# A change to a kernel

A Trainium2 kernel in raw Bass. Each change is traced through the code before it is run; then its result is given, and at the end why.

## The inputs

The reference program's inputs, by name, type and shape:

~~~text
x: float32 [16, 256, 256]
ctx_1024: float32 [16, 77, 256]
L0_xattn_Wq: float32 [256, 256]
L0_xattn_bq: float32 [256]
L0_xattn_Wk: float32 [256, 256]
L0_xattn_bk: float32 [256]
L0_xattn_Wv: float32 [256, 256]
L0_xattn_bv: float32 [256]
L0_xattn_Wo: float32 [256, 256]
L0_xattn_bo: float32 [256]
L0_ffn_gate_w: float32 [8, 256]
L0_ffn_lb_bias: float32 [8]
L0_ffn_w1: float32 [8, 256, 256]
L0_ffn_w2: float32 [8, 256, 256]
L0_ffn_cfc: float32 [256, 256]
L0_ffn_cproj: float32 [256, 256]
~~~

## The kernel

This version passes the check below. Parts that the changes do not touch are left out, as marked.

~~~python
from contextlib import ExitStack
import concourse.bass as bass
import numpy as np
from concourse import mybir
F32 = mybir.dt.float32
BF16 = mybir.dt.bfloat16
I32 = mybir.dt.int32
U32 = mybir.dt.uint32
ALU = mybir.AluOpType
ACT = mybir.ActivationFunctionType
AX = mybir.AxisListType
P = 128
NK = 77
NH = 16
DH = 16
D = 256
KC = D // P
T = 2
TOK = T * P
E = 8
SW = 80
ROUNDS = 4
SPARE = 18
BANK = 512
SB = 3
ORDER = (8, 0, 1, 2, 3, 4, 5, 6, 7)
EXPERTS = E + 1
LN_EPS = 1e-5
class Signal:
    def __init__(self, sem, per):
# ... lines 31 to 37 stand in the diff
    sw_dram = nc.dram_tensor("sw_scratch", [E, TOK], F32, kind="Internal").ap()
    with ExitStack() as stack:
        def sb(name, shape, dt=F32):
            return stack.enter_context(nc.sbuf_tensor(name, shape, dt))
# ... lines 42 to 44 left out
        def sig(name, per=1):
            signals.append(Signal(stack.enter_context(nc.semaphore(name)), per))
            return signals[-1]
# ... lines 48 to 57 left out
        ident = sb("ident", [P, P])
# ... lines 59 to 62 left out
        ones = sb("ones", [P, 1])
        half_pow, neg_half_pow = sb("half_pow", [P, T * E]), sb("neg_half_pow", [P, T])
        x_sb = sb("x_sb", [P, 2, T, D])
        ctx_sb = sb("ctx_sb", [NK, D])
# ... lines 67 to 69 left out
        v_pad = sb("v_pad", [NK, 2, NH, 2 * DH])
# ... lines 71 to 75 left out
        S = sb("S", [P, 2, T, NH, NK])
        top8 = sb("top8", [P, T, NH, 8])
        csum = sb("csum", [P, T, NH * 8])
# ... lines 79 to 89 stand in the diff
        attnT = sb("attnT", [NK, T, NH, P])
        OT = sb("OT", [P, KC, TOK])
# ... lines 92 to 99 left out
        first, chosen = sb("first", [P, T, E]), sb("chosen", [P, T, E])
        sigm, wsel = sb("sigm", [P, T, E]), sb("wsel", [P, T, E])
# ... lines 102 to 108 stand in the diff
        s_ps = ps("s_ps", [P, SB, BANK])
        h_ps = ps("h_ps", [P, 2, KC, TOK])
# ... lines 111 to 114 left out
        x_loaded = [plain(f"x_loaded_{p}") for p in range(2)]
        ctx_loaded = sig("ctx_loaded", 16)
        sw_stored, sw_spread, out_stored = sig("sw_stored", 16), sig("sw_spread", 16), sig("out_stored", 16)
        ctxT_done, ctxT_taken = sig("ctxT_done"), sig("ctxT_taken")
        k_done, k_taken = sig("k_done"), sig("k_taken")
        v_done, v_taken = sig("v_done"), sig("v_taken", 2)
        xT_done, xT_taken = sig("xT_done", T), sig("xT_taken", T)
        q_done, q_taken = sig("q_done", KC), sig("q_taken", KC)
        o_done, o_taken = sig("o_done", T), sig("o_taken", T)
# ... lines 124 to 142 stand in the diff
        f_rstd_ready, x1n_ready = sig("f_rstd_ready"), sig("x1n_ready", T)
        gate_chain, w_ready, sw_ready = sig("gate_chain", 10), sig("w_ready"), sig("sw_ready")
        l1_done, gated, hid_ready, l2_done = (sig(n, EXPERTS) for n in ("l1_done", "gated", "hid_ready", "l2_done"))
# ... lines 146 to 148 left out
        def rt(r, t):
            return r * T + t + 1
# ... lines 151 to 154 left out
        waits_stood = {e: plain(f"waits_stood_{n}") for n, e in
                       (("dve", mybir.EngineType.DVE), ("sp", mybir.EngineType.SP))}
        def stand(eng):
# ... lines 158 to 174 stand in the diff
                sp.wait_ge(ctxT_done.sem, ctxT_done.at(b - 1))
                stand(sp)
                sp.dma_start(ctx_sb[:], ctx_in[b]).then_inc(ctx_loaded.sem, 16)
                sp.wait_ge(xn_ready.sem, xn_ready.at(b - 2))
                stand(sp)
# ... lines 180 to 227 stand in the diff
            pool.dma_start(w2_sb[:, 0:E], w2.rearrange("e (k p) n -> p e k n", p=P)).then_inc(w_ffn, 16)
            pool.dma_start(w2_sb[:, E], chunked(cproj)).then_inc(w_ffn, 16)
            pool.dma_start(gate_sb[:], chunked(gate_w)).then_inc(w_ffn, 16)
            pool.wait_ge(w_att, 16 * N_ATT_LOADS)
            pool.wait_ge(consts, N_CONSTS)
# ... lines 233 to 235 left out
            def new_keys(b):
                pool.wait_ge(k_taken.sem, k_taken.at(b))
                pool.wait_ge(s_done.sem, s_done.at(b - 1))
                pool.tensor_tensor(k_diag[:],
                                   kT[:].rearrange("p c (o k) -> p c o k", o=1).broadcast_to([P, KC, 8, NK]),
                                   head_of[:].rearrange("p (c h o) -> p c h o", c=1, o=1).broadcast_to([P, KC, 8, NK]),
                                   ALU.mult).then_inc(k_diag_ready.sem, 1)
            def new_residual(b, p):
                pool.wait_ge(x_loaded[p], x_loads(b))
                pool.wait_ge(x1_done.sem, x1_done.at(b - 2))
                pool.tensor_tensor(xb[:, p], x_sb[:, p],
                                   bo_sb[:].rearrange("p (o d) -> p o d", o=1).broadcast_to([P, T, D]),
# ... lines 248 to 294 stand in the diff
            for dst, src in ((ident, ident_in), (head_of, head_of_in), (iota, iota_in), (keep, keep_in),
                             (inv_k, inv_k_in), (bq_sb, bq), (bk_sb, bk)):
                act.dma_start(dst[:], src).then_inc(w_att, 16)
            act.dma_start(bv_sb[:], row(bv, NK)).then_inc(w_att, 16)
# ... lines 299 to 315 left out
            def new_turned(b):
                act.wait_ge(q_done.sem, q_done.at(b - 1))
                for t in range(T):
                    act.wait_ge(xT_done.sem, xT_done.at(b, t + 1))
                    act.activation(xnT[:, :, t * P:(t + 1) * P], pair(1 - t), ACT.Copy).then_inc(xT_taken.sem, 1)
# ... lines 321 to 326 left out
            def new_scores(b, p, t):
                act.wait_ge(s_done.sem, s_done.at(b, t + 1))
                act.wait_ge(attn_checked.sem, attn_checked.at(b - 2))
                flat = S[:, p, t].rearrange("p h k -> p (h k)")
                act.activation(flat[:, 0:12 * NK].rearrange("p (a n) -> p a n", a=2), s_ps[:, 0:2, 0:6 * NK],
# ... lines 332 to 351 stand in the diff
                    act.wait_ge(o_done.sem, o_done.at(m - 1, t + 1))
                    act.activation(attnT[:, t, 4 * i:4 * i + 4, :],
                                   s_ps[0:NK, n % SB, :].rearrange("p (h n) -> p h n", h=4),
                                   ACT.Copy).then_inc(aT_taken.sem, 1)
# ... lines 356 to 372 stand in the diff
            def old_square(f, i):
# ... lines 374 to 472 stand in the diff
            def new_queries(b):
                pe.wait_ge(xT_taken.sem, xT_taken.at(b))
                for c in range(KC):
                    for k in range(KC):
                        last = pe.matmul(m_ps[:, 1 - c, 0:TOK], wq_sb[:, k, c * P:(c + 1) * P], xnT[:, k, :],
                                         start=(k == 0), stop=(k == KC - 1))
                    last.then_inc(q_done.sem, 1)
            def new_scores(b, t):
                pe.wait_ge(q_taken.sem, q_taken.at(b))
                pe.wait_ge(k_diag_ready.sem, k_diag_ready.at(b))
                if t:
                    pe.wait_ge(s_taken.sem, s_taken.at(b, t))
                else:
                    pe.wait_ge(aT_taken.sem, aT_taken.at(b - 2))
                for c, h0, n, bank, col in ((0, 0, 6, 0, 0), (0, 6, 2, 1, 0), (1, 0, 4, 1, 2), (1, 4, 4, 2, 0)):
                    last = pe.matmul(s_ps[:, bank, col * NK:(col + n) * NK], qT[:, c, t * P:(t + 1) * P],
# ... lines 489 to 506 stand in the diff
                    for j in (0, 2, 1, 3):
                        h = 4 * i + j
                        c, quad = h // 8, h % 8 // 2
# ... lines 510 to 529 stand in the diff
                        last = pe.matmul(m_ps[:, 0, t * E:(t + 1) * E], x1nT[:, p, k, t * P:(t + 1) * P],
                                         gate_sb[:, k, :], start=(k == 0), stop=(k == KC - 1))
                last.then_inc(logits_done.sem, 1)
            def layer1(f, p, i):
                e = ORDER[i]
                pe.wait_ge(gated.sem, gated.at(f, i - 1))
                for c in range(KC):
                    for k in range(KC):
                        last = pe.matmul(h_ps[:, i % 2, c, :], w1_sb[:, e, k, c * P:(c + 1) * P], x1nT[:, p, k, :],
                                         start=(k == 0), stop=(k == KC - 1))
                last.then_inc(l1_done.sem, 1)
            def layer2(f, i):
                e = ORDER[i]
                pe.wait_ge(hid_ready.sem, hid_ready.at(f, i + 1))
                if i == 0:
                    pe.wait_ge(y_ready.sem, y_ready.at(f - 1))
                for t in range(T):
                    for c in range(KC):
                        last = pe.matmul(y_ps[:, t, :], hid[:, i % 2, c, t * P:(t + 1) * P], w2_sb[:, e, c, :],
# ... lines 549 to 601 stand in the diff
            dve.wait_ge(w_att, 16 * N_ATT_LOADS)
            dve.wait_ge(consts, N_CONSTS)
# ... lines 604 to 622 left out
            def new_values(b, p):
                dve.wait_ge(v_done.sem, v_done.at(b))
                dve.wait_ge(o_done.sem, o_done.at(b - 2))
                src = m_ps[0:NK, 0, 0:D].rearrange("p (a j d) -> p a j d", j=2, d=DH)
                bias = bv_sb[:].rearrange("p (a j d) -> p a j d", j=2, d=DH)
                for j in range(2):
                    dst = v_pad[:, p].rearrange("p (a j) d -> p a j d", j=2)[:, :, j, j * DH:(j + 1) * DH]
                    dve.tensor_tensor(dst, src[:, :, j, :], bias[:, :, j, :], ALU.add).then_inc(v_taken.sem, 1)
            def new_tau(b, p, t):
                dve.wait_ge(s_taken.sem, s_taken.at(b, t + 1))
                stand(dve)
                for h in range(NH):
                    last = dve.max(top8[:, t, h], S[:, p, t, h])
# ... lines 636 to 638 left out
                dve.tensor_tensor_scan(csum[:, t], keep[:], top, 0.0, ALU.mult, ALU.add).then_inc(top_chain.sem, 1)
                dve.wait_ge(top_chain.sem, top_chain.at(b, 3 * t + 2))
                dve.scalar_tensor_tensor(bounds[:, t], csum[:, t], -1.0, inv_k[:], ALU.add, ALU.mult
                                         ).then_inc(top_chain.sem, 1)
# ... lines 643 to 672 stand in the diff
            def mid_check(m, p):
                tau_m = flat(tau[:, p])
                dve.wait_ge(tau_ready.sem, tau_ready.at(m))
# ... lines 676 to 693 stand in the diff
                stand(dve)
# ... lines 695 to 704 stand in the diff
                with dve.Fori(0, SPARE) as s:
                    dve.tensor_tensor(all_r, all_s, tau_row, ALU.subtract).then_inc(spare_step, 1)
                    dve.wait_ge(spare_step, s * K + 1)
                    dve.tensor_scalar(all_r, all_r, 0.0, None, ALU.max).then_inc(spare_step, 1)
# ... lines 709 to 722 left out
                    dve.tensor_tensor(tau_m, tau_m, spare_f[:], ALU.add).then_inc(spare_step, 1)
                    dve.wait_ge(spare_step, s * K + 9)
                    stand(dve)
                dve.tensor_tensor(all_r, all_s, tau_row, ALU.subtract).then_inc(spare_step, 1)
                dve.wait_ge(spare_step, SPARE * K + 1)
# ... lines 728 to 734 stand in the diff
                    dve.tensor_tensor(x1[:, p, t], m_ps[:, t, 0:D], xb[:, p, t], ALU.add).then_inc(x1_done.sem, 1)
# ... lines 736 to 746 stand in the diff
                                  ALU.add).then_inc(gate_chain.sem, 1)
                dve.wait_ge(gate_chain.sem, gate_chain.at(m, 1))
                stand(dve)
                for t in range(T):
                    last = dve.max(best[:, t], biased[:, t])
# ... lines 752 to 773 left out
                dve.tensor_scalar(wsum[:], wsum[:], 1e-6, None, ALU.add).then_inc(gate_chain.sem, 1)
                dve.wait_ge(gate_chain.sem, gate_chain.at(m, 9))
                dve.reciprocal(wrec[:], wsum[:]).then_inc(gate_chain.sem, 1)
                dve.wait_ge(gate_chain.sem, gate_chain.at(m, 10))
                dve.wait_ge(sw_ready.sem, sw_ready.at(m - 1))
# ... lines 779 to 849 stand in the diff
    from concourse.bass_utils import run_bass_kernel_spmd
# ... lines 851 to 871 left out
~~~

## The check

Each version is built for the chip and then run in the instruction-level simulator with its race detector on. The run must end, and the outputs must be finite and agree with the reference within bounds. A version can fail by a data race, a semaphore race, a deadlock, NaN or inf, wrong values, a read of memory that it has not written, or a refusal by the build. The simulator fills memory that was never written with NaN and refuses most reads of bytes that still belong to an earlier tile.

## Change 1, to the kernel above

~~~diff
--- before.py
+++ after.py
@@ -31,7 +31,8 @@
         self.sem, self.per = sem, per
     def at(self, b, k=None):
         k = self.per if k is None else max(k, 0)
-        return (b + 1) * self.per + k
+        value = (b + 1) * self.per + k
+        return max(value, 0) if isinstance(value, int) else value
 def xattn_moe_kernel(nc, x, ctx_in, wq, wk, wv, wo, bq, bk, bv, bo, gate_w, lb_bias, w1, w2, cfc, cproj,
                      ident_in, head_of_in, iota_in, keep_in, inv_k_in, out):
     NB = x.shape[0]
@@ -79,11 +80,11 @@
         bounds = sb("bounds", [P, T, NH * 8])
         tau = sb("tau", [P, 2, T, NH])
         over = sb("over", [P, T, NH, NK])
-        R = sb("R", [P, 2, T, NH, NK])
+        attn = sb("attn", [P, T, NH, NK])
         signs = sb("signs", [P, T, NH, SW], BF16)
-        fold_a, fold_b = sb("fold_a", [P, T, NH, SW // 2], BF16), sb("fold_b", [P, T, NH, SW // 4], BF16)
-        fsum, csign = sb("fsum", [P, T, NH]), sb("csign", [P, T, NH])
-        den, rden, step = sb("den", [P, T, NH]), sb("rden", [P, T, NH]), sb("step", [P, T, NH])
+        fold_a, fold_b = sb("fold_a", [P, T, NH, SW // 2], BF16), sb("fold_b", [P, T * NH, SW // 4], BF16)
+        fsum, den = sb("fsum", [P, T * NH]), sb("den", [P, T * NH])
+        rden, step = sb("rden", [P, T * NH]), sb("step", [P, T * NH])
         spare_f, spare_n, spare_r = (sb(f"spare_{n}", [P, T * NH]) for n in "fnr")
         tol, late, late_any = sb("tol", [P, T * NH]), sb("late", [P, T * NH]), sb("late_any", [P, 1])
         late_count = sb("late_count", [1, 1], I32)
@@ -102,7 +103,7 @@
         wsum, wrec, wnorm = sb("wsum", [P, T]), sb("wrec", [P, T]), sb("wnorm", [P, T, E])
         sw = sb("sw", [P, T, E])
         swT = sb("swT", [E, TOK])
-        sw_all = sb("sw_all", [P, E + 1, TOK])
+        sw_all = sb("sw_all", [P, 2, E + 1, TOK])
         g = sb("g", [P, 2, KC, TOK])
         hid = sb("hid", [P, 2, KC, TOK])
         y = sb("y", [P, T, D])
@@ -124,19 +125,19 @@
         late_done, late_taken = sig("late_done"), sig("late_taken")
         wo_done, x1_done = sig("wo_done", T), sig("x1_done", T)
         x1T_done, x1T_taken = sig("x1T_done", T), sig("x1T_taken", T)
-        logits_done, logits_biased, logits_sigm = sig("logits_done"), sig("logits_biased"), sig("logits_sigm")
+        logits_done, logits_sigm = sig("logits_done"), sig("logits_sigm")
         swT_done, swT_taken = sig("swT_done"), sig("swT_taken")
         k_diag_ready = sig("k_diag_ready")
         s_done, s_taken = sig("s_done", T), sig("s_taken", T)
         veps_ready, rstd_ready, xn_ready = sig("veps_ready", T), sig("rstd_ready"), sig("xn_ready", T)
         ln_chain = sig("ln_chain", 2 * T)
         top_chain = sig("top_chain", 3 * T)
-        tau_first, tau_ready = sig("tau_first", T), sig("tau_ready", ROUNDS * T)
+        tau_first, tau_ready = sig("tau_first", T), sig("tau_ready", ROUNDS)
         over_ready = sig("over_ready", (ROUNDS + 1) * T)
         relu_done, sign_done = sig("relu_done", (ROUNDS + 1) * T), sig("sign_done", ROUNDS * T)
         f_summed, signs_folded = sig("f_summed", (ROUNDS + 1) * T), sig("signs_folded", ROUNDS * T)
-        newton_chain = sig("newton_chain", 5 * ROUNDS * T)
-        late_chain, late_known, attn_checked = sig("late_chain", 5), sig("late_known"), sig("attn_checked")
+        newton_chain = sig("newton_chain", 4 * ROUNDS)
+        late_chain, late_known, attn_checked = sig("late_chain", 4), sig("late_known"), sig("attn_checked")
         aT_done, aT_taken = sig("aT_done", 4 * T), sig("aT_taken", 4 * T)
         xb_ready = sig("xb_ready")
         f_chain, f_veps_ready = sig("f_chain", 2 * T), sig("f_veps_ready", T)
@@ -158,17 +159,20 @@
             eng.sem_inc(waits_stood[eng.engine], 1)
         block = stack.enter_context(nc.Block())
         N_ATT_LOADS = 4 + 10
-        N_CONSTS = 6
+        N_CONSTS = 7
         def turns(eng, turn, first=None):
-            turn(0, 0, new=True)
+            turn(0, 0, 1, new=True)
             if first is not None:
                 first()
-            turn(1, 1, new=True, mid=True)
-            with eng.Fori(2, NB, 2) as b:
-                turn(b, 0, new=True, mid=True, old=True)
-                turn(b + 1, 1, new=True, mid=True, old=True)
-            turn(NB, 0, mid=True, old=True)
-            turn(NB + 1, 1, old=True)
+            turn(1, 1, 0, new=True, mid=True)
+            turn(2, 0, 1, new=True, mid=True, late=True)
+            with eng.Fori(3, NB - 1, 2) as b:
+                turn(b, 1, 0, new=True, mid=True, late=True, old=True)
+                turn(b + 1, 0, 1, new=True, mid=True, late=True, old=True)
+            turn(NB - 1, 1, 0, new=True, mid=True, late=True, old=True)
+            turn(NB, 0, 1, mid=True, late=True, old=True)
+            turn(NB + 1, 1, 0, late=True, old=True)
+            turn(NB + 2, 0, 1, old=True)
         @block.sync
         def _(sp):
             def load(b, p):
@@ -180,48 +184,49 @@
                 sp.wait_ge(xb_ready.sem, xb_ready.at(b - 2))
                 stand(sp)
                 sp.dma_start(x_sb[:, p], x[b].rearrange("(t p) d -> p t d", p=P)).then_inc(x_loaded[p], 16)
-            def spread_weights(f):
+            def spread_weights(f, p):
                 sp.wait_ge(swT_taken.sem, swT_taken.at(f))
                 stand(sp)
                 sp.dma_start(sw_dram[:], swT[:]).then_inc(sw_stored.sem, 16)
                 sp.wait_ge(sw_stored.sem, sw_stored.at(f))
                 stand(sp)
-                sp.wait_ge(gated.sem, gated.at(f - 1))
+                sp.wait_ge(gated.sem, gated.at(f - 2))
                 stand(sp)
-                sp.dma_start(sw_all[:, 0:E, :],
+                sp.dma_start(sw_all[:, p, 0:E, :],
                              sw_dram.rearrange("(a e) n -> a (e n)", a=1).broadcast_to([P, E * TOK])
                              ).then_inc(sw_spread.sem, 16)
             def store(f):
                 sp.wait_ge(y_ready.sem, y_ready.at(f))
                 stand(sp)
                 sp.dma_start(out[f].rearrange("(t p) d -> p t d", p=P), y[:]).then_inc(out_stored.sem, 16)
+            def turn(b, p, q, new=False, late=False, old=False):
+                if new:
+                    load(b + 1, q)
+                if late:
+                    spread_weights(b - 2, p)
+                if old:
+                    store(b - 3)
             sp.dma_start(ctx_sb[:], ctx_in[0]).then_inc(ctx_loaded.sem, 16)
             sp.dma_start(x_sb[:, 0], x[0].rearrange("(t p) d -> p t d", p=P)).then_inc(x_loaded[0], 16)
             for dst, src in ((wk_sb, wk), (wv_sb, wv), (wq_sb, wq), (wo_sb, wo)):
                 sp.dma_start(dst[:], chunked(src)).then_inc(w_att, 16)
-            sp.dma_start(x_sb[:, 1], x[1].rearrange("(t p) d -> p t d", p=P)).then_inc(x_loaded[1], 16)
-            sp.wait_ge(ctxT_done.sem, ctxT_done.at(0))
-            sp.dma_start(ctx_sb[:], ctx_in[1]).then_inc(ctx_loaded.sem, 16)
-            load(2, 0)
-            with sp.Fori(2, NB - 2, 2) as b:
-                for p in range(2):
-                    spread_weights(b + p - 2)
-                    load(b + p + 1, 1 - p)
-                    store(b + p - 2)
-            spread_weights(NB - 4)
-            load(NB - 1, 1)
-            store(NB - 4)
-            for f in (NB - 3, NB - 2, NB - 1):
-                spread_weights(f)
-                store(f)
+            turn(0, 0, 1, new=True)
+            turn(1, 1, 0, new=True)
+            turn(2, 0, 1, new=True, late=True)
+            with sp.Fori(3, NB - 3, 2) as b:
+                turn(b, 1, 0, new=True, late=True, old=True)
+                turn(b + 1, 0, 1, new=True, late=True, old=True)
+            for b in range(NB - 3, NB + 3):
+                turn(b, b % 2, 1 - b % 2, new=b < NB - 1, late=b < NB + 2, old=True)
             sp.wait_ge(out_stored.sem, out_stored.at(NB - 1))
         @block.gpsimd
         def _(pool):
             for s in signals:
                 pool.sem_inc(s.sem, s.per)
             pool.sem_inc(x_loaded[1], 8)
-            for t, v in ((ones, 1.0), (half_pow, 0.5), (neg_half_pow, -0.5), (v_pad, 0.0), (signs, 0.0),
-                         (sw_all[:, E, :], 1.0)):
+            for t, v in ((ones, 1.0), (half_pow, 0.5), (neg_half_pow, -0.5), (v_pad, 0.0),
+                         (signs[:, :, :, NK:SW - 1], 26.0), (signs[:, :, :, SW - 1:], 25.0),
+                         (sw_all[:, :, E, :], 1.0)):
                 pool.memset(t[:], v).then_inc(consts, 1)
             pool.dma_start(w1_sb[:, 0:E], w1.rearrange("e (k p) n -> p e k n", p=P)).then_inc(w_ffn, 16)
             pool.dma_start(w1_sb[:, E], chunked(cfc)).then_inc(w_ffn, 16)
@@ -248,47 +253,46 @@
                                    ALU.add).then_inc(xb_ready.sem, 1)
             def subtract(b, p, r, t):
                 if r:
-                    pool.wait_ge(tau_ready.sem, tau_ready.at(b, rt(r - 1, t)))
-                    pool.wait_ge(sign_done.sem, sign_done.at(b, rt(r - 1, t)))
+                    pool.wait_ge(tau_ready.sem, tau_ready.at(b, r))
                 else:
                     pool.wait_ge(tau_first.sem, tau_first.at(b, t + 1))
                     pool.wait_ge(relu_done.sem, relu_done.at(b - 1, rt(ROUNDS, t)))
                 pool.tensor_tensor(over[:, t], S[:, p, t],
                                    tau[:, p, t].rearrange("p (h o) -> p h o", o=1).broadcast_to([P, NH, NK]),
                                    ALU.subtract).then_inc(over_ready.sem, 1)
-            def mid_rstd(m):
+            def late_rstd(m):
                 pool.wait_ge(f_veps_ready.sem, f_veps_ready.at(m))
                 pool.tensor_tensor(f_rstd[:], f_veps[:], neg_half_pow[:], ALU.pow).then_inc(f_rstd_ready.sem, 1)
-            def mid_roots(m):
+            def late_weight_roots(m):
                 pool.wait_ge(w_ready.sem, w_ready.at(m))
                 pool.wait_ge(swT_done.sem, swT_done.at(m - 1))
                 pool.tensor_tensor(sw[:].rearrange("p t e -> p (t e)"), wnorm[:].rearrange("p t e -> p (t e)"),
                                    half_pow[:], ALU.pow).then_inc(sw_ready.sem, 1)
-            def turn(b, p, new=False, mid=False, old=False):
+            def turn(b, p, q, new=False, mid=False, late=False, old=False):
                 if new:
                     new_rstd(b)
                 if mid:
-                    subtract(b - 1, 1 - p, 2, 0)
-                    subtract(b - 1, 1 - p, 2, 1)
+                    for t in range(T):
+                        subtract(b - 1, q, 1, t)
                 if new:
                     new_keys(b)
                 if mid:
-                    subtract(b - 1, 1 - p, 3, 0)
-                    subtract(b - 1, 1 - p, 3, 1)
+                    for t in range(T):
+                        subtract(b - 1, q, 2, t)
                 if new:
                     new_residual(b, p)
                 if mid:
-                    subtract(b - 1, 1 - p, 4, 0)
-                    subtract(b - 1, 1 - p, 4, 1)
-                if new:
-                    subtract(b, p, 0, 0)
-                    subtract(b, p, 0, 1)
-                if new:
-                    subtract(b, p, 1, 0)
-                    subtract(b, p, 1, 1)
-                if mid:
-                    mid_rstd(b - 1)
-                    mid_roots(b - 1)
+                    for t in range(T):
+                        subtract(b - 1, q, 3, t)
+                if late:
+                    late_rstd(b - 2)
+                    late_weight_roots(b - 2)
+                if mid:
+                    for t in range(T):
+                        subtract(b - 1, q, 4, t)
+                if new:
+                    for t in range(T):
+                        subtract(b, p, 0, t)
             turns(pool, turn)
         @block.scalar
         def _(act):
@@ -332,20 +336,20 @@
                                ACT.Copy, scale=DH ** -0.5)
                 act.activation(flat[:, 12 * NK:], s_ps[:, 2, 0:4 * NK], ACT.Copy, scale=DH ** -0.5
                                ).then_inc(s_taken.sem, 1)
-            def relu_sign(b, p, r, t):
+            def sign_relu(b, r, t):
                 act.wait_ge(over_ready.sem, over_ready.at(b, rt(r, t)))
                 if r:
-                    act.wait_ge(f_summed.sem, f_summed.at(b, rt(r - 1, t)))
+                    act.wait_ge(signs_folded.sem, signs_folded.at(b, rt(r - 1, t)))
                 else:
-                    act.wait_ge(aT_done.sem, aT_done.at(b - 2))
-                act.activation(R[:, p, t], over[:, t], ACT.Relu).then_inc(relu_done.sem, 1)
-                if r < ROUNDS:
-                    if r:
-                        act.wait_ge(signs_folded.sem, signs_folded.at(b, rt(r - 1, t)))
-                    else:
-                        act.wait_ge(signs_folded.sem, signs_folded.at(b - 1, rt(ROUNDS - 1, t)))
-                    act.activation(signs[:, t, :, 0:NK], over[:, t], ACT.Sign).then_inc(sign_done.sem, 1)
-            def mid_product(m, t):
+                    act.wait_ge(signs_folded.sem, signs_folded.at(b - 1, rt(ROUNDS - 1, t)))
+                act.activation(signs[:, t, :, 0:NK], over[:, t], ACT.Sign).then_inc(sign_done.sem, 1)
+                act.wait_ge(sign_done.sem, sign_done.at(b, rt(r, t)))
+                act.activation(over[:, t], over[:, t], ACT.Relu).then_inc(relu_done.sem, 1)
+            def mid_attention(m, t):
+                act.wait_ge(over_ready.sem, over_ready.at(m, rt(ROUNDS, t)))
+                act.wait_ge(aT_done.sem, aT_done.at(m - 1))
+                act.activation(attn[:, t], over[:, t], ACT.Relu).then_inc(relu_done.sem, 1)
+            def late_product(m, t):
                 for i in range(4):
                     n = 4 * t + i
                     act.wait_ge(aT_done.sem, aT_done.at(m, n + 1))
@@ -356,17 +360,17 @@
                 act.wait_ge(o_done.sem, o_done.at(m, t + 1))
                 act.wait_ge(wo_done.sem, wo_done.at(m - 1))
                 act.activation(OT[:, :, t * P:(t + 1) * P], pair(t), ACT.Copy).then_inc(o_taken.sem, 1)
-            def mid_turned(m, p):
+            def late_turned(m, p):
                 act.wait_ge(l1_done.sem, l1_done.at(m - 2))
                 for t in range(T):
                     act.wait_ge(x1T_done.sem, x1T_done.at(m, t + 1))
                     act.activation(x1nT[:, p, :, t * P:(t + 1) * P], pair(t), ACT.Copy).then_inc(x1T_taken.sem, 1)
-            def mid_sigmoids(m):
+            def late_sigmoids(m):
                 act.wait_ge(logits_done.sem, logits_done.at(m))
                 act.wait_ge(w_ready.sem, w_ready.at(m - 1))
                 act.activation(sigm[:].rearrange("p t e -> p (t e)"), m_ps[:, 0, 0:T * E],
                                ACT.Sigmoid).then_inc(logits_sigm.sem, 1)
-            def old_roots(f):
+            def late_roots(f):
                 act.wait_ge(swT_done.sem, swT_done.at(f))
                 act.wait_ge(sw_stored.sem, sw_stored.at(f - 1))
                 act.activation(swT[:], m_ps[0:E, 1, 0:TOK], ACT.Copy).then_inc(swT_taken.sem, 1)
@@ -374,99 +378,94 @@
                 act.wait_ge(gated.sem, gated.at(f, i + 1))
                 act.wait_ge(l2_done.sem, l2_done.at(f, i - 1))
                 act.activation(hid[:, i % 2], g[:, i % 2], ACT.Square).then_inc(hid_ready.sem, 1)
-            def turn(b, p, new=False, mid=False, old=False):
-                if old:
-                    old_roots(b - 2)
+            def turn(b, p, q, new=False, mid=False, late=False, old=False):
+                def square(i):
+                    if old:
+                        old_square(b - 3, i)
                 if new:
                     new_ctx_keys(b)
-                if mid:
-                    relu_sign(b - 1, 1 - p, 2, 0)
+                if late:
+                    late_product(b - 2, 0)
+                square(0)
                 if new:
                     new_turned(b)
-                if mid:
-                    relu_sign(b - 1, 1 - p, 2, 1)
-                if old:
-                    old_square(b - 2, 0)
-                if new:
                     new_queries(b)
-                if mid:
-                    relu_sign(b - 1, 1 - p, 3, 0)
+                if late:
+                    late_product(b - 2, 1)
+                if mid:
+                    sign_relu(b - 1, 1, 0)
+                    sign_relu(b - 1, 1, 1)
+                square(1)
                 if new:
                     new_scores(b, p, 0)
-                if mid:
-                    relu_sign(b - 1, 1 - p, 3, 1)
-                if old:
-                    old_square(b - 2, 1)
+                square(2)
+                if mid:
+                    sign_relu(b - 1, 2, 0)
                 if new:
                     new_scores(b, p, 1)
                 if mid:
-                    relu_sign(b - 1, 1 - p, 4, 0)
-                if old:
-                    old_square(b - 2, 2)
-                if mid:
-                    relu_sign(b - 1, 1 - p, 4, 1)
-                if old:
-                    old_square(b - 2, 3)
-                if new:
-                    relu_sign(b, p, 0, 0)
-                if old:
-                    old_square(b - 2, 4)
-                if new:
-                    relu_sign(b, p, 0, 1)
-                if mid:
-                    mid_product(b - 1, 0)
-                if old:
-                    old_square(b - 2, 5)
-                if mid:
-                    mid_product(b - 1, 1)
-                if new:
-                    relu_sign(b, p, 1, 0)
-                if old:
-                    old_square(b - 2, 6)
-                if new:
-                    relu_sign(b, p, 1, 1)
-                if old:
-                    old_square(b - 2, 7)
-                if mid:
-                    mid_turned(b - 1, 1 - p)
-                    mid_sigmoids(b - 1)
-                if old:
-                    old_square(b - 2, 8)
+                    sign_relu(b - 1, 2, 1)
+                square(3)
+                if late:
+                    late_turned(b - 2, p)
+                square(4)
+                if late:
+                    late_sigmoids(b - 2)
+                if mid:
+                    sign_relu(b - 1, 3, 0)
+                    sign_relu(b - 1, 3, 1)
+                square(5)
+                if mid:
+                    mid_attention(b - 1, 0)
+                square(6)
+                if mid:
+                    mid_attention(b - 1, 1)
+                if late:
+                    late_roots(b - 2)
+                square(7)
+                if new:
+                    sign_relu(b, 0, 0)
+                    sign_relu(b, 0, 1)
+                square(8)
             turns(act, turn)
         @block.tensor
         def _(pe):
             pe.wait_ge(w_att, 16 * N_ATT_LOADS)
             pe.wait_ge(consts, N_CONSTS)
-            def old_roots(f):
+            def late_roots(f):
                 pe.wait_ge(sw_ready.sem, sw_ready.at(f))
                 pe.wait_ge(x1T_taken.sem, x1T_taken.at(f, 2))
                 for t in range(T):
                     last = pe.transpose(m_ps[0:E, 1, t * P:(t + 1) * P], sw[:, t, :], ident[:])
                 last.then_inc(swT_done.sem, 1)
-            def new_keys_values(b, old):
+            def new_context(b):
                 pe.wait_ge(ctx_loaded.sem, ctx_loaded.at(b))
+                pe.wait_ge(gate_chain.sem, gate_chain.at(b - 3, 1))
+                pe.wait_ge(v_taken.sem, v_taken.at(b - 1))
                 for k in range(KC):
                     last = pe.transpose(m_ps[:, 0, k * NK:(k + 1) * NK], ctx_sb[:, k * P:(k + 1) * P],
                                         ident[0:NK, 0:NK])
                 last.then_inc(ctxT_done.sem, 1)
+            def new_keys(b):
                 pe.wait_ge(ctxT_taken.sem, ctxT_taken.at(b))
-                if old:
-                    pe.wait_ge(swT_taken.sem, swT_taken.at(b - 2))
+                pe.wait_ge(late_taken.sem, late_taken.at(b - 2))
                 for c in range(KC):
                     for k in range(KC):
                         last = pe.matmul(m_ps[:, 1, c * NK:(c + 1) * NK], wk_sb[:, k, c * P:(c + 1) * P],
                                          ctxT[:, k, :], start=(k == 0), stop=(k == KC - 1))
                 last.then_inc(k_done.sem, 1)
+            def new_values(b):
+                pe.wait_ge(q_taken.sem, q_taken.at(b))
                 for k in range(KC):
                     last = pe.matmul(m_ps[0:NK, 0, 0:D], ctxT[:, k, :], wv_sb[:, k, :],
                                      start=(k == 0), stop=(k == KC - 1))
                 last.then_inc(v_done.sem, 1)
-            def new_turned(b):
+            def new_turned(b, late):
                 pe.wait_ge(k_taken.sem, k_taken.at(b))
                 for t in range(T):
                     pe.wait_ge(xn_ready.sem, xn_ready.at(b, t + 1))
-                    if t == 1:
-                        pe.wait_ge(v_taken.sem, v_taken.at(b))
+                    if t == 1 and late:
+                        pe.wait_ge(o_taken.sem, o_taken.at(b - 2, 1))
                     for k in range(KC):
                         last = pe.transpose(m_ps[:, 1 - t, k * P:(k + 1) * P], xn[:, t, k * P:(k + 1) * P], ident[:])
                     last.then_inc(xT_done.sem, 1)
@@ -489,18 +488,25 @@
                                      k_diag[:, c, h0:h0 + n, :].rearrange("p h k -> p (h k)"),
                                      start=True, stop=True)
                 last.then_inc(s_done.sem, 1)
-            def mid_late(m):
+            def mid_unsettled(m, late):
                 pe.wait_ge(late_known.sem, late_known.at(m))
+                if late:
+                    pe.wait_ge(swT_taken.sem, swT_taken.at(m - 1))
                 pe.matmul(m_ps[0:1, 1, 0:1], late_any[:], ones[:], start=True, stop=True).then_inc(late_done.sem, 1)
-            def mid_product(m, p, t, new):
+            def late_product(m, p, t, new):
                 pe.wait_ge(attn_checked.sem, attn_checked.at(m))
-                if new:
-                    pe.wait_ge(s_taken.sem, s_taken.at(m + 1))
+                if new and t == 0:
+                    pe.wait_ge(ctxT_taken.sem, ctxT_taken.at(m + 2))
+                elif new:
+                    pe.wait_ge(q_taken.sem, q_taken.at(m + 2, 1))
+                elif t == 0:
+                    pe.wait_ge(gate_chain.sem, gate_chain.at(m - 1, 1))
+                pe.wait_ge(s_taken.sem, s_taken.at(m + 1 if new else NB - 1))
                 for i in range(4):
                     n = 4 * t + i
                     pe.wait_ge(aT_taken.sem, aT_taken.at(m, n - SB + 1))
                     for j in range(4):
-                        last = pe.transpose(s_ps[0:NK, n % SB, j * P:(j + 1) * P], R[:, p, t, 4 * i + j, :], ident[:])
+                        last = pe.transpose(s_ps[0:NK, n % SB, j * P:(j + 1) * P], attn[:, t, 4 * i + j, :], ident[:])
                     last.then_inc(aT_done.sem, 1)
                 for i in range(4):
                     pe.wait_ge(aT_taken.sem, aT_taken.at(m, 4 * t + i + 1))
@@ -510,20 +516,22 @@
                         last = pe.matmul(m_ps[32 * quad:32 * quad + 32, t, c * P:(c + 1) * P], v_pad[:, p, h, :],
                                          attnT[:, t, h, :], start=(h % 2 == 0), stop=(h % 2 == 1))
                 last.then_inc(o_done.sem, 1)
-            def mid_output(m):
+            def late_output(m, new):
+                if new:
+                    pe.wait_ge(v_taken.sem, v_taken.at(m + 2))
                 for t in range(T):
                     pe.wait_ge(o_taken.sem, o_taken.at(m, t + 1))
                     for c in range(KC):
                         last = pe.matmul(m_ps[:, t, 0:D], OT[:, c, t * P:(t + 1) * P], wo_sb[:, c, :],
                                          start=(c == 0), stop=(c == KC - 1))
                     last.then_inc(wo_done.sem, 1)
-            def mid_turned(m):
+            def late_turned(m):
                 for t in range(T):
                     pe.wait_ge(x1n_ready.sem, x1n_ready.at(m, t + 1))
                     for k in range(KC):
                         last = pe.transpose(m_ps[:, t, k * P:(k + 1) * P], x1n[:, t, k * P:(k + 1) * P], ident[:])
                     last.then_inc(x1T_done.sem, 1)
-            def mid_route(m, p):
+            def late_route(m, p):
                 pe.wait_ge(x1T_taken.sem, x1T_taken.at(m))
                 for t in range(T):
                     for k in range(KC):
@@ -549,53 +557,59 @@
                                          start=(i == 0 and t == 0 and c == 0),
                                          stop=(i == EXPERTS - 1 and c == KC - 1), skip_group_check=True)
                 last.then_inc(l2_done.sem, 1)
-            def turn(b, p, new=False, mid=False, old=False):
-                def expert(i):
-                    layer2(b - 2, i)
-                    if i + 2 < EXPERTS:
-                        layer1(b - 2, p, i + 2)
-                if old:
-                    layer1(b - 2, p, 0)
-                    old_roots(b - 2)
-                if new:
-                    new_keys_values(b, old)
-                if old:
-                    layer1(b - 2, p, 1)
-                if new:
-                    new_turned(b)
-                if old:
-                    expert(0)
+            def turn(b, p, q, new=False, mid=False, late=False, old=False):
+                def l1(i):
+                    if old:
+                        layer1(b - 3, q, i)
+                def l2(i):
+                    if old:
+                        layer2(b - 3, i)
+                l1(0)
+                if new:
+                    new_context(b)
+                l1(1)
+                if new:
+                    new_keys(b)
+                if late:
+                    late_product(b - 2, p, 0, new)
+                if new:
+                    new_turned(b, late)
+                l2(0)
                 if new:
                     new_queries(b)
+                l1(2)
+                if late:
+                    late_product(b - 2, p, 1, new)
+                if new:
+                    new_values(b)
+                l2(1)
+                if new:
                     new_scores(b, 0)
-                if old:
-                    expert(1)
+                l1(3)
+                if late:
+                    late_output(b - 2, new)
+                l2(2)
                 if new:
                     new_scores(b, 1)
-                if old:
-                    expert(2)
-                    expert(3)
-                if mid:
-                    mid_late(b - 1)
-                if old:
-                    expert(4)
-                if mid:
-                    mid_product(b - 1, 1 - p, 0, new)
-                if old:
-                    expert(5)
-                if mid:
-                    mid_product(b - 1, 1 - p, 1, new)
-                if old:
-                    expert(6)
-                if mid:
-                    mid_output(b - 1)
-                if old:
-                    expert(7)
-                if mid:
-                    mid_turned(b - 1)
-                    mid_route(b - 1, 1 - p)
-                if old:
-                    expert(8)
+                l1(4)
+                l2(3)
+                if late:
+                    late_turned(b - 2)
+                l1(5)
+                l2(4)
+                if late:
+                    late_route(b - 2, p)
+                l1(6)
+                l2(5)
+                l1(7)
+                l2(6)
+                if late:
+                    late_roots(b - 2)
+                l1(8)
+                if mid:
+                    mid_unsettled(b - 1, late)
+                l2(7)
+                l2(8)
             turns(pe, turn, lambda: pe.wait_ge(w_ffn, 16 * 5))
         @block.vector
         def _(dve):
@@ -643,30 +657,29 @@
                 dve.wait_ge(top_chain.sem, top_chain.at(b, 3 * t + 3))
                 dve.tensor_reduce(tau[:, p, t], bounds[:, t].rearrange("p (h k) -> p h k", k=8), AX.X, ALU.max
                                   ).then_inc(tau_first.sem, 1)
-            def newton(b, p, r, t, between):
-                n0 = 5 * (r * T + t)
-                if r == 0:
-                    dve.wait_ge(tau_first.sem, tau_first.at(b, t + 1))
-                dve.wait_ge(relu_done.sem, relu_done.at(b, rt(r, t)))
-                dve.tensor_reduce(fsum[:, t], R[:, p, t], AX.X, ALU.add).then_inc(f_summed.sem, 1)
-                dve.wait_ge(sign_done.sem, sign_done.at(b, rt(r, t)))
-                dve.tensor_tensor(fold_a[:, t], signs[:, t, :, 0:SW // 2], signs[:, t, :, SW // 2:], ALU.add
-                                  ).then_inc(signs_folded.sem, 1)
+            def newton(b, p, r, between):
+                n0 = 4 * r
+                for t in range(T):
+                    dve.wait_ge(sign_done.sem, sign_done.at(b, rt(r, t)))
+                    dve.tensor_tensor(fold_a[:, t], signs[:, t, :, 0:SW // 2], signs[:, t, :, SW // 2:], ALU.add
+                                      ).then_inc(signs_folded.sem, 1)
+                    dve.wait_ge(relu_done.sem, relu_done.at(b, rt(r, t)))
+                    dve.tensor_reduce(fsum[:, t * NH:(t + 1) * NH], over[:, t], AX.X, ALU.add
+                                      ).then_inc(f_summed.sem, 1)
+                dve.wait_ge(signs_folded.sem, signs_folded.at(b, rt(r, 1)))
+                halves = fold_a[:].rearrange("p t h k -> p (t h) k")
+                dve.tensor_tensor(fold_b[:], halves[:, :, 0:SW // 4], halves[:, :, SW // 4:], ALU.add
+                                  ).then_inc(newton_chain.sem, 1)
                 between()
-                dve.wait_ge(signs_folded.sem, signs_folded.at(b, rt(r, t)))
-                dve.tensor_tensor(fold_b[:, t], fold_a[:, t, :, 0:SW // 4], fold_a[:, t, :, SW // 4:], ALU.add
-                                  ).then_inc(newton_chain.sem, 1)
                 dve.wait_ge(newton_chain.sem, newton_chain.at(b, n0 + 1))
-                dve.tensor_reduce(csign[:, t], fold_b[:, t], AX.X, ALU.add).then_inc(newton_chain.sem, 1)
+                dve.tensor_reduce(den[:], fold_b[:], AX.X, ALU.add).then_inc(newton_chain.sem, 1)
                 dve.wait_ge(newton_chain.sem, newton_chain.at(b, n0 + 2))
-                dve.tensor_scalar(den[:, t], csign[:, t], float(NK), None, ALU.add).then_inc(newton_chain.sem, 1)
+                dve.reciprocal(rden[:], den[:]).then_inc(newton_chain.sem, 1)
                 dve.wait_ge(newton_chain.sem, newton_chain.at(b, n0 + 3))
-                dve.reciprocal(rden[:, t], den[:, t]).then_inc(newton_chain.sem, 1)
+                dve.scalar_tensor_tensor(step[:], fsum[:], -1.0, rden[:], ALU.add, ALU.mult
+                                         ).then_inc(newton_chain.sem, 1)
                 dve.wait_ge(newton_chain.sem, newton_chain.at(b, n0 + 4))
-                dve.scalar_tensor_tensor(step[:, t], fsum[:, t], -1.0, rden[:, t], ALU.add, ALU.mult
-                                         ).then_inc(newton_chain.sem, 1)
-                dve.wait_ge(newton_chain.sem, newton_chain.at(b, n0 + 5))
-                dve.scalar_tensor_tensor(tau[:, p, t], step[:, t], 2.0, tau[:, p, t], ALU.mult, ALU.add
+                dve.scalar_tensor_tensor(flat(tau[:, p]), step[:], 2.0, flat(tau[:, p]), ALU.mult, ALU.add
                                          ).then_inc(tau_ready.sem, 1)
             def flat(ap):
                 return ap.rearrange("p t h -> p (t h)")
@@ -676,18 +689,19 @@
                 dve.scalar_tensor_tensor(tol[:], tau_m, -1.0, tau_m, ALU.mult, ALU.max).then_inc(late_chain.sem, 1)
                 for t in range(T):
                     dve.wait_ge(relu_done.sem, relu_done.at(m, rt(ROUNDS, t)))
-                    dve.tensor_reduce(fsum[:, t], R[:, p, t], AX.X, ALU.add).then_inc(f_summed.sem, 1)
+                    dve.tensor_reduce(fsum[:, t * NH:(t + 1) * NH], attn[:, t], AX.X, ALU.add
+                                      ).then_inc(f_summed.sem, 1)
                 dve.wait_ge(late_chain.sem, late_chain.at(m, 1))
                 dve.tensor_scalar(tol[:], tol[:], 1.0, 5e-7, ALU.max, ALU.mult).then_inc(late_chain.sem, 1)
                 dve.wait_ge(late_chain.sem, late_chain.at(m, 2))
-                dve.tensor_tensor(tol[:], tol[:], flat(den[:]), ALU.mult).then_inc(late_chain.sem, 1)
+                dve.tensor_tensor(tol[:], tol[:], den[:], ALU.mult).then_inc(late_chain.sem, 1)
                 dve.wait_ge(late_chain.sem, late_chain.at(m, 3))
                 dve.wait_ge(f_summed.sem, f_summed.at(m))
-                dve.scalar_tensor_tensor(late[:], flat(fsum[:]), -1.0, tol[:], ALU.add, ALU.is_gt
+                dve.scalar_tensor_tensor(late[:], fsum[:], -1.0, tol[:], ALU.add, ALU.is_gt
                                          ).then_inc(late_chain.sem, 1)
                 dve.wait_ge(late_chain.sem, late_chain.at(m, 4))
                 dve.tensor_reduce(late_any[:], late[:], AX.X, ALU.add).then_inc(late_known.sem, 1)
-            def mid_settle(m, p):
+            def late_settle(m, p):
                 dve.wait_ge(late_done.sem, late_done.at(m))
                 dve.tensor_copy(late_count[:], m_ps[0:1, 1, 0:1]).then_inc(late_taken.sem, 1)
                 dve.wait_ge(late_taken.sem, late_taken.at(m))
@@ -695,10 +709,9 @@
                 count = dve.value_load(late_count[0:1, 0:1], min_val=0, max_val=P * T * NH)
                 with dve.If(count > 0):
                     spare_steps(p)
-                dve.engine_nop().then_inc(late_chain.sem, 1)
                 dve.engine_nop().then_inc(attn_checked.sem, 1)
             def spare_steps(p):
-                all_s, all_r = (a[:, p].rearrange("p t h k -> p (t h) k") for a in (S, R))
+                all_s, all_r = (a.rearrange("p t h k -> p (t h) k") for a in (S[:, p], attn[:]))
                 tau_m = flat(tau[:, p])
                 tau_row = tau_m.rearrange("p (h o) -> p h o", o=1).broadcast_to([P, T * NH, NK])
                 K = 9
@@ -728,7 +741,7 @@
                 dve.tensor_scalar(all_r, all_r, 0.0, None, ALU.max).then_inc(spare_step, 1)
                 dve.wait_ge(spare_step, SPARE * K + 2)
                 dve.sem_clear(spare_step)
-            def mid_stats(m, p):
+            def late_stats(m, p):
                 dve.wait_ge(xb_ready.sem, xb_ready.at(m))
                 for t in range(T):
                     dve.wait_ge(wo_done.sem, wo_done.at(m, t + 1))
@@ -736,11 +749,11 @@
                 for t in range(T):
                     dve.wait_ge(x1_done.sem, x1_done.at(m, t + 1))
                     norm_stats(m, t, x1[:, p, t], f_stats, f_mv, f_veps, f_chain, f_veps_ready)
-            def mid_norm(m, p):
+            def late_norm(m, p):
                 dve.wait_ge(f_rstd_ready.sem, f_rstd_ready.at(m))
                 for t in range(T):
                     normalise(t, x1n, x1[:, p, t], f_mv, f_rstd, x1n_ready)
-            def mid_gate(m):
+            def late_gate(m):
                 dve.wait_ge(logits_sigm.sem, logits_sigm.at(m))
                 dve.tensor_tensor(biased[:], m_ps[:, 0, 0:T * E].rearrange("p (t e) -> p t e", t=T),
                                   lb_sb[:].rearrange("p (o e) -> p o e", o=1).broadcast_to([P, T, E]),
@@ -779,71 +792,66 @@
                 dve.tensor_tensor(wnorm[:], wsel[:],
                                   wrec[:].rearrange("p (t o) -> p t o", o=1).broadcast_to([P, T, E]),
                                   ALU.mult).then_inc(w_ready.sem, 1)
-            def old_gates(f, i):
+            def old_gates(f, p, i):
                 e = ORDER[i]
                 if i == 1:
                     dve.wait_ge(sw_spread.sem, sw_spread.at(f))
                 dve.wait_ge(l1_done.sem, l1_done.at(f, i + 1))
                 dve.wait_ge(hid_ready.sem, hid_ready.at(f, i - 1))
                 dve.scalar_tensor_tensor(g[:, i % 2], h_ps[:, i % 2], 0.0,
-                                         sw_all[:, e:e + 1, :].broadcast_to([P, KC, TOK]),
+                                         sw_all[:, p, e:e + 1, :].broadcast_to([P, KC, TOK]),
                                          ALU.max, ALU.mult).then_inc(gated.sem, 1)
             def old_finish(f, p):
                 dve.wait_ge(l2_done.sem, l2_done.at(f))
                 dve.wait_ge(out_stored.sem, out_stored.at(f - 1))
                 for t in range(T):
                     dve.tensor_tensor(y[:, t], y_ps[:, t, :], x1[:, p, t], ALU.add).then_inc(y_ready.sem, 1)
-            def turn(b, p, new=False, mid=False, old=False):
-                items = list(range(EXPERTS)) if old else []
-                def gates():
-                    if items:
-                        old_gates(b - 2, items.pop(0))
-                def nothing():
-                    pass
+            def turn(b, p, q, new=False, mid=False, late=False, old=False):
+                def gates(i):
+                    if old:
+                        old_gates(b - 3, q, i)
+                if late:
+                    late_settle(b - 2, p)
                 if new:
                     new_stats(b, p)
+                gates(0)
+                if new:
                     new_norm(b, p)
-                gates()
+                if mid:
+                    newton(b - 1, q, 1, lambda: gates(1))
+                else:
+                    gates(1)
+                gates(2)
                 if new:
                     new_values(b, p)
                 if mid:
-                    newton(b - 1, 1 - p, 2, 0, nothing)
-                    newton(b - 1, 1 - p, 2, 1, gates)
-                    newton(b - 1, 1 - p, 3, 0, nothing)
+                    newton(b - 1, q, 2, lambda: None)
                 if new:
                     new_tau(b, p, 0)
-                if mid:
-                    newton(b - 1, 1 - p, 3, 1, gates)
+                gates(3)
+                if late:
+                    late_stats(b - 2, p)
+                if mid:
+                    newton(b - 1, q, 3, lambda: gates(4))
+                else:
+                    gates(4)
+                if late:
+                    late_norm(b - 2, p)
                 if new:
                     new_tau(b, p, 1)
-                gates()
-                if mid:
-                    mid_check(b - 1, 1 - p)
-                if new:
-                    newton(b, p, 0, 0, gates)
-                if mid:
-                    mid_settle(b - 1, 1 - p)
-                if new:
-                    newton(b, p, 0, 1, gates)
-                gates()
-                if new:
-                    newton(b, p, 1, 0, nothing)
-                while len(items) > 2:
-                    gates()
-                if mid:
-                    mid_stats(b - 1, 1 - p)
-                gates()
-                if mid:
-                    mid_norm(b - 1, 1 - p)
-                if new:
-                    newton(b, p, 1, 1, gates)
-                gates()
-                if mid:
-                    mid_gate(b - 1)
-                while items:
-                    gates()
+                gates(5)
+                if late:
+                    late_gate(b - 2)
+                gates(6)
+                if mid:
+                    mid_check(b - 1, q)
+                gates(7)
+                if new:
+                    newton(b, p, 0, lambda: gates(8))
+                else:
+                    gates(8)
                 if old:
-                    old_finish(b - 2, p)
+                    old_finish(b - 3, q)
             turns(dve, turn)
 def kernel(**inputs):
     import concourse.bacc as bacc
~~~

### Trace

1. The hunks, in order.
- `at` clamps plain integers at 0.
- `R` (two parities) becomes the single `attn`; `fold_b`, `fsum`, `den`, `rden` and `step` are flattened; `csign` is gone.
- `sw_all` gets two parities.
- Signals: `logits_biased` removed; `tau_ready` per 4, `newton_chain` per 16, `late_chain` per 4.
- `turns` has a third stage `late` (image b-2), and `old` becomes b-3. `N_CONSTS` is 7.
- SP: turns with load, spread and store.
- Pool: seven memsets; subtract rounds 1 to 4 for b-1, round 0 for b.
- ACT: `sign_relu` with an in-place Relu on `over`, `mid_attention` to `attn`, a new turn order.
- PE: context, keys and values split; new waits on `m_ps` banks 0 and 1; a new turn order.
- DVE: `newton` runs both tiles together; `mid_check`, `late_settle`, and a new turn order.

2. Space and constants. `R` held 2*2*16*77*4 = 19712 B per partition and `attn` holds 9856; `sw_all` grows from 9*256*4 = 9216 to 18432. The net is -640 B, before the loss of `csign`. The memsets are ones, half_pow, neg_half_pow, v_pad, two slices of signs and one of sw_all, so 7, equal to `N_CONSTS`. The sign padding covers columns 77 and 78 at 26 and column 79 at 25, sum 77 = NK, which replaces the removed `+ float(NK)`. The folded values are small integers, exact in bf16. Closed.

3. Does each new count match? `late_chain` gets tol, tol, tol, late: 4. `newton_chain` gets fold_b, den, rden, step: 4 per round, 16 per image. `tau_ready` gets one per round, and `subtract` waits `tau_ready.at(b, r)`. `f_summed` gets 8 in the rounds plus 2 in `mid_check`, so 10. All match. At b=0, `gate_chain.at(-3, 1)` = -20+1, clamped to 0; in turn 3 it is 11, the first increment after the starting 10.

4. Can `over` be overwritten while still read? `sign_relu` waits for `sign_done` before the Relu in place. DVE sums `over` before `tau_ready`, through its chain: `step` reads `fsum`, then tau. Pool's next subtract waits `tau_ready`. For round 0 it waits `relu_done.at(b - 1, rt(ROUNDS, t))`, which is the read by `mid_attention`. Closed. `attn` is rewritten only after `aT_done.at(m - 1)`, and the PE transposes follow `attn_checked`, so check and spare steps are over too.

5. Turn 0 (new only) and turn 1 (new, mid). In turn 1 ACT issues ctx_keys, turned, queries, sign_relu(0,1,*), new_scores 0, sign_relu(0,2,0), new_scores 1, sign_relu(0,2,1), sign_relu(0,3,*), mid_attention(0,*), then sign_relu(1,0,*). DVE does new_norm, newton 1, new_values, newton 2, new_tau 0, newton 3, new_tau 1, mid_check, newton(1, round 0). Newton 2 needs `sign_relu(0,2,1)`, behind new_scores 1. PE reaches scores 1 without waiting on newton 2: its `late_output` and experts are absent. Newton 3 needs Pool's round 3 subtract after `new_residual(1)`, which waits `x1_done.at(-1)` = 2, already given at the start. Turn 1 ends.

6. Turn 2 (new, mid, late) up to newton 2. DVE: late_settle(0), new_stats, new_norm, newton(1, round 1). The last needs ACT's `sign_relu(1,1,*)`, behind `late_product(0,1)`. PE's `late_product(0, 0, 1)` waits `q_taken.at(2, 1)`; whose write of xn comes from DVE's new_norm, ahead of newton 1. It moves. PE `new_values(2)` then waits `q_taken.at(2)`; DVE takes v, and PE's `late_output(0)` waits `v_taken.at(2)`, placed on DVE before newton 2. ACT `new_scores(2,0,1)` precedes `sign_relu(1,2,1)`, and PE reaches scores 1 after late_output. Newton 2 runs, then new_tau 0, then `late_stats(0)`, whose `wo_done` is available.

7. Turn 2 after that. Does ACT reach round 3's signs before DVE needs them? The ACT turn reads, after `sign_relu(b - 1, 2, 1)`: `square(3)`, then `late_turned(b - 2, p)`, `square(4)`, `late_sigmoids(b - 2)`, and only then `sign_relu(b - 1, 3, 0)`. `late_turned(0)` waits `x1T_done.at(0, 1)` = 2+1 = 3. The starting value is 2, so PE's `late_turned(0)` must supply the increment. That one waits `x1n_ready.at(0, 1)` = 3, again with 2 given at the start.

8. Who raises `x1n_ready`? The printed call is `normalise(t, x1n, x1[:, p, t], f_mv, f_rstd, x1n_ready)` in DVE's `late_norm`. In the DVE turn the order is `late_stats(b - 2, p)`, `newton(b - 1, q, 3, ...)`, then `late_norm(b - 2, p)`. Newton round 3 begins with `dve.wait_ge(sign_done.sem, sign_done.at(b, rt(r, t)))`. For image 1, tile 0: rt(3,0) = 7, so the value is 2*8+7 = 23.

9. Count `sign_done` at that point: 8 from the start, 8 for image 0 (rounds 0 to 3, two tiles), 2 for image 1 round 0 in turn 1, 2 for round 1 and 2 for round 2 in turn 2. That is 22. The 23rd is ACT's `sign_relu(1,3,0)`, behind `late_turned(0)` in ACT's program order. The circle is DVE newton 3 -> ACT sign_relu round 3 -> ACT late_turned -> PE late_turned -> DVE late_norm -> DVE newton 3. Nothing in it depends on timing, and every engine's waits block what it issues later.

10. Could another increment break the circle? `x1n_ready` has T per image and only late_norm(0) raises it for image 0; sign increments come only from `sign_relu`. The normalise body is left out, but its call stands after newton 3 in the DVE program. No break.

11. The same arrangement with the experts, turn 3 on: `square(4)` waits `gated.at(f, 5)`, while `gates(4)` is the `between()` of newton 3, after its sign waits. ACT has `square(4)` before `sign_relu(b - 1, 3, 0)`. That is a second circle, in later turns, which the first one hides.

12. Remaining places, briefly. `mid_unsettled` writes bank 1 of `m_ps` and `new_keys` waits `late_taken.at(b - 2)` before reusing it. `sw_all[:, p]` for f is rewritten after `gated.at(f - 2)`, its last reader of that parity. `x1[:, q]` is read by `old_finish(b - 3, q)` before turn b+1 writes it. `x1nT[:, p]` waits `l1_done.at(m - 2)`. These close.

13. Weighing. Memory hazards traced in turns 0 to 2 are ordered and the operands are of kinds already used. The circle in turn 2 is met on every schedule, before any output is stored. The forecast is a deadlock in turn 2, with DVE waiting for `sign_done` at 23 while ACT waits for `x1T_done` at 3.

Verdict before the run: it deadlocks (chance of passing: 2 in 100).

### Result

The version deadlocked.

~~~text
DeadlockException: Deadlock detected!
simulate(): machine quiescent with 42 timeline(s) still parked — deadlock:
  core 0 I-1917: parked on SemWait { wait: SyncWait { sync_type: semaphore, id: 157, ant_name: Some("x1n_ready"), wait_mode: sem_ge_imm, wait_value: Some(3), wait_reg: None }, receive_overhead_ns: 29 }
  core 0 I-3711: parked on SemWait { wait: SyncWait { sync_type: semaphore, id: 144, ant_name: Some("sign_done"), wait_mode: sem_ge_imm, wait_value: Some(23), wait_reg: None }, receive_overhead_ns: 7 }
[cut]
~~~

## Trying a fix

Steps 8 and 9 found it: PE's park on `x1n_ready` at 3 and DVE's on `sign_done` at 23 are two sides of their circle; the rest is cut. Moving ACT's round-3 signs ahead of `late_turned` and `square(4)` opens it and step 11's circle; moving `late_norm` opens one.

~~~diff
--- before.py
+++ after.py
@@ -407,4 +407,7 @@
                     sign_relu(b - 1, 2, 1)
                 square(3)
+                if mid:
+                    sign_relu(b - 1, 3, 0)
+                    sign_relu(b - 1, 3, 1)
                 if late:
                     late_turned(b - 2, p)
@@ -412,7 +415,4 @@
                 if late:
                     late_sigmoids(b - 2)
-                if mid:
-                    sign_relu(b - 1, 3, 0)
-                    sign_relu(b - 1, 3, 1)
                 square(5)
                 if mid:
~~~

Round 3's signs now need only Pool's subtract, which follows `newton` round 2 and `late_stats`, and `square(3)`, whose `gates(3)` stands before `newton` round 3. DVE can then reach `gates(4)` and `late_norm`, feeding `square(4)` and `late_turned`. Counts and space are unchanged, and the order within each signal is kept. The remaining risk is a hazard in later turns or in left-out lines that the deadlock hid; the printed waits of those turns appear to close. Chance of passing: 83 in 100.

The patched version passed the check.

The pass confirms that neither circle is left: turns from 3 on, where the experts run, also end. The patch cures the fault by order alone, though it was not run on a chip. In a turn that runs `newton` round 3 on DVE, `late_turned` and `square(4)` could never finish ahead of round 3's signs, so the patch gives up no order that worked. The forecast's "need only" is too narrow: `sign_relu` also waits for `signs_folded`, which newton round 2 raises earlier.

## Why change 1 failed

The rule: a blocked wait holds back everything its engine issues later. Before the change, ACT issued `relu_sign` of round 3 ahead of `mid_turned`, in the same order as DVE's newton 3 and `mid_norm`. The Trainium skill's page "Debugging Trainium Hangs" lists unsatisfiable semaphore waits as a cause of hangs, so a chip would hang too (not run).

The trace in hindsight. The forecast was right, with the right cause. Steps 7 to 9 decided it, and their values recount correctly.

Step 10 rests on the left-out body of `normalise`; the parked wait on `x1n_ready` supports its reading. ACT's wait for `x1T_done` at 3 is not in the printed part of the message.

The second circle, in step 11, follows from the code but was not reached.

To carry over. When the work of any engine is reordered, as when a software pipeline gains a stage, take each wait in every engine's program and check that the chain of increments it needs does not pass through work that same engine issues later, including work passed as a callback behind other waits.
